# A change to a kernel

A Trainium2 kernel in raw Bass. Each change is traced through the code before it is run; then its result is given, and at the end why.

## The inputs

From the reference program:

~~~python
kernel_name = 'mk_adaln_d1_jaxref_r8_f4a0f6'
~~~

The reference program's inputs, by name, type and shape:

~~~text
L0_attn_x: float32 [2, 1024, 256]
L0_attn_Wq: float32 [256, 2048]
L0_attn_bq: float32 [2048]
L0_attn_Wk: float32 [256, 2048]
L0_attn_bk: float32 [2048]
L0_attn_Wv: float32 [256, 2048]
L0_attn_bv: float32 [2048]
L0_attn_Wo: float32 [2048, 256]
L0_attn_bo: float32 [256]
L0_ffn_wq_gate: int32 [704, 256]
L0_ffn_s_gate: float32 [704]
L0_ffn_wq_up: int32 [704, 256]
L0_ffn_s_up: float32 [704]
L0_ffn_wq_down: int32 [256, 704]
L0_ffn_s_down: float32 [256]
L0_c: float32 [2, 256]
L0_wmod: float32 [256, 1536]
~~~

## The kernel

This version passes the check below. Parts that the changes do not touch are left out, as marked.

~~~python
from contextlib import ExitStack
import numpy as np
import concourse.bass as bass
from concourse import mybir
F32 = mybir.dt.float32
F32R = mybir.dt.float32r
BF16 = mybir.dt.bfloat16
I32 = mybir.dt.int32
ALU = mybir.AluOpType
ACT = mybir.ActivationFunctionType
AX = mybir.AxisListType.X
P = 128
BATCH, SEQ, DIM = 2, 1024, 256
HEADS, DH = 16, 128
INNER = HEADS * DH
HID = 704
TOK = BATCH * SEQ
KT = DIM // P
NQ = SEQ // P
NTT = TOK // P
CH = 512
NCH = TOK // CH
HM = (HID + P - 1) // P
HLAST = HID - (HM - 1) * P
PAIRS = HEADS // 2
UNITS = 2 * BATCH
TILES = UNITS * NQ
EPS = 1e-5
SCALE = DH ** -0.5
WHOLE = 256.0
ZERO_POINT = 128.0
MASKED = -3.0e38
COL_BQ, COL_BK, COL_BV = 0, HEADS, 2 * HEADS
COL_C = 3 * HEADS
COL_SG = COL_C + BATCH * KT
COL_SU = COL_SG + HM
COL_SD = COL_SU + HM
NCOLS = COL_SD + KT
SROWS = NCOLS - COL_SG
MOD_SA, MOD_CA, MOD_SB, MOD_CB, MOD_GA, MOD_GB = (KT * j for j in range(6))
LATE_PAIRS = [(which, p) for p in range(HM // 2) for which in range(2)]
DOWN_PAIRS = HM // 2
GU = 8
GU_F32 = 4
MOMENTS_AT = {9: 3}
# ... lines 46 to 52 stand in the diff
P_BLOCKS = 18
T_GROUPS = [(t + 4) // 4 for t in ORDER]
T_FIRST = [sum(T_GROUPS[:s]) for s in range(NQ)]
T_UNIT = sum(T_GROUPS)
ALL_UNITS = PAIRS * UNITS
WQ, WK, WV, WO = range(4)
TENSOR_PLAN = """make:K0+ make:Q0+ scores:0 turn:6.0- turn:7.0- scores:1 scores:2 turn:7.1- make:P0- turn:0.0
        make:P1- scores:3 turn:1.0 make:W00- make:K1+ scores:4 turn:1.1 make:W01- turn:2.0 make:Q1+
        make:W10- scores:5 turn:3.0 make:W11- turn:3.1 make:V0 turn:4.0 scores:6 make:V1 turn:5.0 scores:7
        turn:5.1"""
SCALAR_PLAN = """out:K0+ exp:7- turn:6.0- exp:0 split:V out:Q0+ turn:7.0- turn:7.1- high:P0- turn:0.0 exp:1 exp:2
        high:P1- high:K0+ high:Q0+ turn:1.0 out:K1+ turn:1.1 split:K exp:3 turn:2.0 exp:4 out:Q1+ turn:3.0
        split:Q exp:5 turn:3.1 turn:4.0 high:V0 high:K1+ high:V1 turn:5.0 exp:6 split:O turn:5.1 high:Q1+"""
VECTOR_PLAN = """max:0 turn:6.0- turn:7.0- turn:7.1- max:1 low:P0- add:K0+ max:2 turn:0.0 add:Q0+ low:P1- max:3
        sum:W00- turn:1.0 max:4 sum:W01- turn:1.1 turn:2.0 sum:W10- max:5 turn:3.0 sum:W11- add:K1+ turn:3.1
        turn:4.0 max:6 low:V0 add:Q1+ low:V1 max:7 turn:5.0 turn:5.1"""
POOL_PLAN = """rotate:K0+ split:V rotate:Q0+ low:K0+ low:Q0+ rotate:K1+ split:K rotate:Q1+ split:Q low:K1+ low:Q1+
        split:O"""
PLANS_30 = {
    TENSOR_PLAN: """make:K0+ make:Q0+ scores:0 turn:6.0- turn:7.0- scores:1 scores:2 turn:7.1- make:P0- turn:0.0
        make:P1- scores:3 turn:1.0 make:W00- make:K1+ scores:4 turn:1.1 make:W01- turn:2.0 make:Q1+
        make:W10- scores:5 turn:3.0 make:W11- make:L0 turn:3.1 make:L1 turn:4.0 scores:6 make:L2 make:L3 turn:5.0 scores:7
        make:L4 turn:5.1 make:L5""",
    SCALAR_PLAN: """out:K0+ exp:7- turn:6.0- exp:0 out:Q0+ turn:7.0- turn:7.1- float:3 high:P0- turn:0.0 exp:1 exp:2
        high:P1- high:K0+ high:Q0+ turn:1.0 out:K1+ turn:1.1 exp:3 turn:2.0 exp:4 out:Q1+ turn:3.0
        exp:5 turn:3.1 out:L0 turn:4.0 out:L1 high:K1+ out:L2 turn:5.0 out:L3 exp:6 turn:5.1 out:L4 high:Q1+ out:L5""",
    VECTOR_PLAN: """largest:0 max:0 turn:6.0- turn:7.0- turn:7.1- max:1 low:P0- add:K0+ max:2 turn:0.0 add:Q0+ largest:1
        low:P1- max:3 sum:W00- turn:1.0 max:4 sum:W01- turn:1.1 turn:2.0 sum:W10- max:5 turn:3.0 sum:W11- add:K1+ turn:3.1
        turn:4.0 max:6 largest:2 add:Q1+ max:7 turn:5.0 turn:5.1"""}
PLANS_31 = {
    TENSOR_PLAN: """make:K0+ make:Q0+ scores:0 turn:6.0- turn:7.0- scores:1 scores:2 turn:7.1- make:P0- turn:0.0
        make:P1- scores:3 turn:1.0 make:W00- make:X scores:4 turn:1.1 make:W01- make:D0 turn:2.0
        make:W10- scores:5 turn:3.0 make:W11- turn:3.1 make:D1 turn:4.0 scores:6 make:D2 turn:5.0 scores:7 turn:5.1""",
    SCALAR_PLAN: """out:K0+ exp:7- turn:6.0- exp:0 out:Q0+ turn:7.0- turn:7.1- high:P0- turn:0.0 exp:1 exp:2
        high:P1- turn:1.0 turn:1.1 exp:3 out:D0 turn:2.0 exp:4 turn:3.0
        exp:5 normal:0 turn:3.1 out:D1 turn:4.0 normal:1 exp:6 normal:2 turn:5.0 out:D2 turn:5.1 normal:3""",
    VECTOR_PLAN: """max:0 turn:6.0- turn:7.0- turn:7.1- max:1 low:P0- max:2 turn:0.0 largest:3
        low:P1- max:3 sum:W00- turn:1.0 width:X max:4 sum:W01- turn:1.1 moments:0 turn:2.0 sum:W10- max:5 turn:3.0
        sum:W11- newton:0 turn:3.1 turn:4.0 max:6 max:7 turn:5.0 turn:5.1"""}
ENDING = {
    TENSOR_PLAN: """turn:6.0- make:H0 turn:7.0- make:H1 turn:7.1- make:P0- make:P1- ffn:0 make:W00- make:W01- ffn:1
# ... lines 94 to 101 stand in the diff
def unit_plan(plan, u):
    out = []
    last = {ALL_UNITS - 3: UNIT_29, ALL_UNITS - 2: PLANS_30, ALL_UNITS - 1: PLANS_31, ALL_UNITS: ENDING}
    plan = last.get(u, {}).get(plan, plan)
    for token in plan.split():
        what, name = token.rstrip("+-").split(":")
        v = u + {"+": 1, "-": -1}.get(token[-1], 0)
        if what == "split":
            which = "QKVO".index(name)
            n = v // UNITS + (which != WO)
            if v % UNITS == (0 if which == WO else 2) and n < PAIRS and v < ALL_UNITS:
# ... lines 113 to 119 stand in the diff
                out.append((what, v, ("qk", v, int(name[0] == "K"), int(name[1]))))
            elif v == ALL_UNITS and what in ("make", "out") and name[1] == "0":
                out.append((what, v, ("gate", "KQ".index(name[0]))))
        elif name[0] == "V":
            piece = ("v", 2 * (v // UNITS) + 1 + v % UNITS // 2, v % 2 * 2 + int(name[1]))
            if v >= 0 and piece[1] < 2 * PAIRS:
                out.append((what, v, piece))
        elif v == -1 and name[0] == "P":
            out.append((what, v, ("v", 0, 2 + int(name[1]))))
        elif 0 <= v < ALL_UNITS:
            if name[0] == "P":
                out.append((what, v, ("pv", v, int(name[1]))))
            elif name[0] == "W":
                out.append((what, v, ("wo", v, int(name[1]), int(name[2]))))
            else:
                out.append((what, v, tuple(int(x) for x in name.split("."))))
    return out
FIRST_QK = [("qk", 0, 1, 0), ("qk", 0, 0, 0), ("qk", 0, 1, 1), ("qk", 0, 0, 1)]
FIRST_V = [("v", 0, 0), ("v", 0, 1)]
BEFORE_LOOP = FIRST_QK + FIRST_V + [piece for what, _, piece in unit_plan(TENSOR_PLAN, 0) if what == "make"]
PIECES = FIRST_QK + FIRST_V + [piece for u in range(ALL_UNITS + 1) for what, _, piece in unit_plan(TENSOR_PLAN, u)
                               if what == "make"]
PIECE_AT = {piece: n for n, piece in enumerate(PIECES)}
RANK = {piece: sum(other[0] == piece[0] for other in PIECES[:n]) for piece, n in PIECE_AT.items()}
PER_PASS = {"qk": 4 * UNITS, "v": 2 * UNITS, "pv": 2 * UNITS, "wo": 4 * UNITS, "gate": 0, "late": 0, "down": 0, "h": 0, "width": 0}
PIECES_PER_PASS = sum(PER_PASS.values())
class Span:
    def __init__(self, first, last, i=None):
        self.i = i
        self.units = range(first, last) if i is None else range(first + UNITS, last + UNITS)
    def work(self, plan):
        return [x for u in self.units for x in unit_plan(plan, u)]
    def count(self, n, per_round):
        return n if self.i is None else self.i * per_round + (n - per_round)
    def pieces(self, piece):
        return self.count(PIECE_AT[piece] + 1, PIECES_PER_PASS)
    def rank(self, piece, more=0):
        return self.count(RANK[piece] + more, PER_PASS[piece[0]])
    def bank(self, piece):
        return PIECE_AT[piece] % 2
    def before(self, piece):
        n = PIECE_AT[piece]
        return PIECES[n - 2] if n >= 2 else None
    def tiles(self, u, step):
        return self.count(u * NQ + step, TILES)
    def passes(self, n):
        return self.count(n, 1)
    def groups(self, u, step, more=0):
        return self.count(u * T_UNIT + T_FIRST[step] + more, UNITS * T_UNIT)
def unit_batch(u):
    return u // 2 % BATCH
def build(nc, x, wq, bq, wk, bk, wv, bv, wo, bo, wq_gate, s_gate, wq_up, s_up, wq_down, s_down, c, wmod,
          cos, sin, out):
    with ExitStack() as ctx:
        def sem(name):
            return ctx.enter_context(nc.semaphore(name))
        base = (nc.sbuf_base + 31) // 32 * 32
        KB = 1024
        A_HTH, A_HTL, A_Y = 0, 16 * KB, 32 * KB
        A_QK, A_V, A_PT = 48 * KB, 80 * KB, 112 * KB
        A_W, A_ROPE, A_RAW, A_P, A_SMALL = 148 * KB, 172 * KB, 188 * KB, 194 * KB, 194 * KB + 512 * P_BLOCKS
# ... lines 181 to 191 left out
        y = at("y", A_Y, [P, NTT, DIM], F32)
# ... lines 193 to 200 left out
        wo_hi = at("wo_hi", A_WO, [P, 2, DIM], F32R)
        wo_lo = at("wo_lo", A_WO + 2 * KB, [P, 2, DIM], F32R)
# ... lines 203 to 209 left out
        wo_raw = at("wo_raw", A_RAW + 4 * KB, [P, 2, DIM], F32)
# ... lines 211 to 225 left out
        newton = small("newton", [P, NTT], F32)
# ... lines 227 to 230 left out
        x_in = at("x_in", A_QK, [P, NTT, DIM], F32)
        wmod_a = at("wmod_a", A_QK + 24 * KB, [P, KT, 4, DIM], F32)
        xn = at("xn", A_PT, [P, NTT, DIM], F32)
        h32 = at("h32", A_PT + 28 * KB, [P, 4, CH], F32)
        wmod_g = at("wmod_g", A_V + 8 * KB, [P, KT, 2, DIM], F32)
        wo_all = at("wo_all", A_Y, [P, HEADS, DIM], F32)
# ... lines 237 to 241 left out
        bo_wide = at("bo_wide", A_P + 1536, [P, DIM], F32)
        x2 = at("x2", A_QK, [P, NTT, DIM], F32)
        int_main = [at("int_gate", A_HTH, [P, 4, DIM], I32), at("int_up", A_HTH + 8 * KB, [P, 4, DIM], I32)]
        f_main = [at("f_gate", A_HTH, [P, 4, DIM], F32), at("f_up", A_HTH + 8 * KB, [P, 4, DIM], F32)]
        int_rest = at("int_rest", A_HTL, [P, 2, HM - 4, DIM], I32)
        f_rest = at("f_rest", A_HTL, [P, 2, HM - 4, DIM], F32)
# ... lines 248 to 251 left out
        wd_hi = at("wd_hi", A_W, [P, HM, DIM], F32R)
        wd_full = at("wd_full", A_QK + 16 * KB, [P, HM, DIM], F32)
        h2_32 = [at("h2_32a", A_HTH + 4 * KB, [P, 2, CH], F32), at("h2_32b", A_HTH + 12 * KB, [P, 2, CH], F32),
                 at("h2_32c", A_V + 8 * KB, [P, 2, CH], F32), at("h2_32d", A_V + 12 * KB, [P, 2, CH], F32)]
        g_row = [at("ga_row", A_V + 22 * KB, [P, BATCH, DIM], F32), at("gb_row", A_QK + 22 * KB, [P, BATCH, DIM], F32)]
        xn2 = [at("xn2_0", A_HTL + 4 * KB, [P, 4, DIM], F32), at("xn2_1", A_HTL + 12 * KB, [P, 4, DIM], F32),
               at("xn2_2", A_V + 24 * KB, [P, 4, DIM], F32), at("xn2_3", A_V + 28 * KB, [P, 4, DIM], F32)]
        gu = [at("gu_a", A_ROPE + 11 * KB, [P, 2, CH], F32), at("gu_b", A_PT + 32 * KB, [P, 2, CH], F32)]
# ... lines 260 to 267 left out
        largest = small("largest", [P, 7], F32)
        largest_rest, largest_last = largest[:, 2:4], largest[:, 4:6]
# ... lines 270 to 304 left out
        dve_chain = sem("dve_chain")
# ... lines 306 to 314 left out
        piece_made = sem("piece_made")
        y_added = sem("y_added")
# ... lines 317 to 329 left out
        g_ready = sem("g_ready")
        ints_ready = [sem(f"int_{x}_ready") for x in ("gate", "up", "rest", "down")]
        x2_in_ready = [sem(f"x2_in_ready{n}") for n in range(NCH)]
        x2_ready = sem("x2_ready")
# ... lines 334 to 358 left out
        wmod_t = wmod.rearrange("(k p) (j d) -> p k j d", p=P, d=DIM)
# ... lines 360 to 374 left out
        def gu_at(n, size):
            return gu[n % GU_F32 // 2][0:size, n % 2, :]
# ... lines 377 to 388 left out
        def _(sp):
# ... lines 390 to 397 left out
            def load_mod(j, part, done):
                sp.dma_start(wmod_a[:, :, j, :], wmod_t[:, :, part, :]).then_inc(done, 16)
# ... lines 400 to 414 left out
            def swap_halves(ps, piece):
# ... lines 416 to 418 left out
                half = DH // 2
                for a, b in ((0, half), (half, 0)):
                    sp.dma_start(dst[a:a + half, q, :], src[b:b + half, q, :])\
# ... lines 422 to 443 left out
            sp.dma_start(bo_wide[:, :], bo.rearrange("(a n) -> a n", a=1).broadcast_to([P, DIM]))\
# ... lines 445 to 449 left out
            for j, part in enumerate((2, 5)):
                sp.dma_start(wmod_g[:, :, j, :], wmod_t[:, :, part, :]).then_inc(wmod_b_ready, 16)
# ... lines 452 to 456 left out
            sp.wait_ge(piece_made, PIECE_AT[("qk", ALL_UNITS - 3, 0, 1)] + 1)
# ... lines 458 to 462 left out
            run(Span(ALL_UNITS - 3, ALL_UNITS - 2))
# ... lines 464 to 466 left out
            run(Span(ALL_UNITS - 2, ALL_UNITS - 1))
            def load_x2(n):
                sp.dma_start(x2[:, 4 * n:4 * n + 4, :], x_t[:, 4 * n:4 * n + 4, :]).then_inc(x2_in_ready[n], 16)
            sp.wait_ge(scores_ready, (ALL_UNITS - 1) * NQ)
            load_x2(0)
            load_x2(1)
            sp.wait_ge(scores_ready, ALL_UNITS * NQ)
# ... lines 474 to 480 left out
        def _(pool):
            pool.memset(s_rows[:, :], 0.0).then_inc(zeroed, 1)
            pool.memset(largest[:, :], 0.0).then_inc(largest_cleared, 1)
# ... lines 484 to 494 left out
            def rotate(ps, piece):
                q, chunk = RANK[piece] % 2, piece[3]
                pool.wait_ge(swapped_ready[q], ps.count((RANK[piece] - 4) // 2 * 32 + 32, PER_PASS["qk"] // 2 * 32))
                cs = slice(chunk * CH, chunk * CH + CH)
                pool.tensor_tensor(swapped[:, q, :], swapped[:, q, :], sin_sb[:, cs], ALU.mult)
                pool.tensor_tensor(straight[:, q, :], straight[:, q, :], cos_sb[:, cs], ALU.mult).then_inc(rotated, 1)
# ... lines 501 to 504 left out
                pool.tensor_tensor(lo, rope_buffers(piece)[0][:, RANK[piece] % 2, :], hi.bitcast(F32), ALU.subtract)\
                    .then_inc(qk_ready, 1)
            w_low(WK, 0)
            w_low(WQ, 0)
            w_low(WV, 0)
            pool.wait_ge(tables_ready, 32)
            for n, piece in enumerate(FIRST_QK):
                buf = rope_buffers(piece)[1][:, n % 2, :]
                pool.wait_ge(first_swapped[n], 32)
                pool.tensor_tensor(buf, buf, sin_sb[:, piece[3] * CH:piece[3] * CH + CH], ALU.mult).then_inc(rotated, 1)
            def run(ps):
                for what, x, piece in ps.work(POOL_PLAN):
                    if what == "rotate":
                        rotate(ps, piece)
                    elif what == "low":
                        qk_low(ps, piece)
                    else:
                        w_low(x, ps.passes(piece))
            run(Span(0, 1))
            with pool.Fori(0, LAST) as i:
                run(Span(1, 1 + UNITS, i))
            run(Span(1 + LAST * UNITS, ALL_UNITS + 1))
            def residual(n, half):
                part = (slice(None), slice(4 * n, 4 * n + 4), slice(None))
                if half == 0:
                    pool.wait_ge(x2_in_ready[n], 16)
                    pool.tensor_tensor(y[part], y[part], g_row[0][:, n // 2, None, :].broadcast_to([P, 4, DIM]), ALU.mult)\
                        .then_inc(pool_chain, 1)
                else:
                    pool.wait_ge(pool_chain, 3 + n)
                    pool.tensor_tensor(x2[part], x2[part], y[part], ALU.add).then_inc(x2_ready, 1)
            pool.wait_ge(g_ready, 1)
            pool.wait_ge(y_added, 1 + 4 * (ALL_UNITS - 2))
            for n in range(NCH // 2):
                residual(n, 0)
                residual(n, 1)
            def late_high(n):
                which, first, size = late_span(n)
                pool.wait_ge(late_full, n + 1)
                pool.tensor_copy(wg_hi[which][:, :, first:first + size], wg_full[which][:, :, first:first + size])\
                    .then_inc(late_ready, 1)
            def down_high(n):
                pool.wait_ge(down_full, n + 1)
                if n < DOWN_PAIRS - 1:
                    ins = pool.tensor_copy(wd_hi[:, 2 * n:2 * n + 2, :], wd_full[:, 2 * n:2 * n + 2, :])
                else:
                    pool.tensor_copy(wd_hi[:, 2 * n, :], wd_full[:, 2 * n, :])
                    ins = pool.tensor_copy(wd_hi[0:HLAST, 2 * n + 1, :], wd_full[0:HLAST, 2 * n + 1, :])
                ins.then_inc(down_ready, 1)
            def h2_low(n):
                pool.wait_ge(h2_hi_ready, n + 1)
                part = (slice(None), n % KT, slice(n // KT * CH, n // KT * CH + CH))
                pool.tensor_tensor(hT_lo[part], h2_at(n), hT_hi[part].bitcast(F32), ALU.subtract).then_inc(h2_ready, 1)
            for n in range(len(LATE_PAIRS)):
                late_high(n)
            down_high(0)
            h2_low(0)
# ... lines 562 to 579 stand in the diff
        @block.scalar
        def _(act):
            def w_high(j):
                raw, hi, _ = w_buffers[j]
                nc.scalar.activation(hi, raw, ACT.Copy).then_inc(w_hi_ready[j], 1)
            def qk_out(ps, piece):
                _, unit, which, _ = piece
                q = RANK[piece] % 2
                act.wait_ge(piece_made, ps.pieces(piece))
                if RANK[piece] >= 4:
                    act.wait_ge(qk_ready, ps.rank(piece, -1))
                act.nop(nofuse=True)
                head = ps.count(unit // UNITS * 2 + unit % 2, 2)
                bias = (bq_s if which == 0 else cols[:, COL_BK:COL_BK + HEADS])[:, bass.ds(head, 1)]
                nc.scalar.activation(rope_buffers(piece)[0][:, q, :], ps_r[:, ps.bank(piece), :], ACT.Identity, bias=bias,
                                     scale=SCALE if which == 0 else 1.0).then_inc(straight_ready, 1)
            def gate_out(ps, piece):
                act.wait_ge(piece_made, ps.pieces(piece))
                nc.scalar.activation(g_row[piece[1]][:, :, :],
                                     ps_r[:, ps.bank(piece), :].rearrange("p (b n) -> p b n", b=BATCH), ACT.Copy)\
                    .then_inc(g_ready, 1)
            def qk_high(ps, piece):
                _, unit, which, chunk = piece
                act.wait_ge(qk_sum, ps.rank(piece, 1))
                hi, _ = qk_at(unit % 2, which, chunk * CH, CH)
                nc.scalar.activation(hi, rope_buffers(piece)[0][:, RANK[piece] % 2, :], ACT.Copy).then_inc(qk_hi_ready, 1)
            def v_high(ps, piece):
                _, pb, j = piece
                act.wait_ge(piece_made, ps.pieces(piece))
                nc.scalar.activation(v_hi[:, pb % BATCH, 2 * j:2 * j + 2, :],
                                     ps_r[:, ps.bank(piece), :].rearrange("p (t n) -> p t n", t=2),
                                     ACT.Copy).then_inc(v_hi_ready, 1)
            def o_high(ps, piece):
                act.wait_ge(piece_made, ps.pieces(piece))
                nc.scalar.activation(o_hi[:, piece[2], :], ps_r[:, ps.bank(piece), :], ACT.Copy).then_inc(o_hi_ready, 1)
            def col_out(first, size, n):
                act.wait_ge(cols_turned, n)
                nc.scalar.activation(cols[:, first:first + size], ps_s[:, 0, COLS_BANK[n - 1]:COLS_BANK[n - 1] + size],
                                     ACT.Copy).then_inc(cols_ready, 1)
            def mod_out(n):
                act.wait_ge(mod_made, n + 1)
                first, last = ((MOD_SA, MOD_SB), (MOD_SB, MOD_GB + KT))[n]
                nc.scalar.activation(mod[:, first:last, :],
                                     ps_s[:, 1, CH * n:CH * n + (last - first) * BATCH].rearrange("p (j b) -> p j b", b=BATCH),
                                     ACT.Copy).then_inc(mod_ready, 1)
            def roots(n, tiles):
                act.wait_ge(var_ready, n)
                nc.scalar.activation(root[:, tiles], var[:, tiles], ACT.Sqrt).then_inc(root_ready, 1)
            def h_out(n):
                k, b = n % KT, n // KT // 2
                act.wait_ge(xn_turned, n + 1)
                if n >= 4:
                    act.wait_ge(hT_ready, n - 3)
                src, shift, gain = ps_t[:, n % 2, :], mod[:, k, b:b + 1], mod[:, KT + k, b:b + 1]
                nc.scalar.activation(h32[:, n % 4, :], src, ACT.Identity, bias=shift, scale=gain)
                nc.scalar.activation(hT_hi[:, k, n // KT * CH:n // KT * CH + CH], src, ACT.Identity, bias=shift,
                                     scale=gain).then_inc(hhi_ready, 1)
# ... lines 637 to 639 left out
            roots(1, slice(0, NTT // 2))
# ... lines 641 to 651 left out
            for n, piece in enumerate(FIRST_QK):
                qk_out(Span(0, 0), piece)
                if n == 2:
                    roots(2, slice(NTT // 2, NTT))
# ... lines 656 to 680 left out
            def to_float(which):
# ... lines 682 to 684 left out
                elif which == 2:
# ... lines 686 to 696 left out
            def down_out(ps, piece):
# ... lines 698 to 702 left out
                else:
                    nc.scalar.activation(wd_full[:, 2 * n, :], ps_r[:, bank, 0:DIM], ACT.Copy)
                    ins = nc.scalar.activation(wd_full[0:HLAST, 2 * n + 1, :], ps_r[0:HLAST, bank, DIM:2 * DIM], ACT.Copy)
                ins.then_inc(down_full, 1)
            def normal(t):
                act.wait_ge(rstd2_ready, t // 4 + 1)
                nc.scalar.activation(xn2[t // 4][:, t % 4, :], x2[:, t, :], ACT.Identity, bias=shift_x2[:, t:t + 1],
# ... lines 710 to 746 left out
            def do(ps, what, x, piece):
                if what == "exp":
                    exponentials(ps, x, *piece)
                elif what == "turn":
                    turn_out(ps, x, *piece)
                elif what == "split":
                    split_weights(ps, x, piece)
                elif what == "float":
                    to_float(*piece)
                elif what == "normal":
                    normal(*piece)
                elif what == "tanh":
                    gate_tanh(*piece)
                elif what == "gu":
                    gu_high(*piece)
                elif what == "out":
# ... lines 763 to 771 left out
            run(Span(1 + LAST * UNITS, ALL_UNITS + 1))
            for n in range(HM, NCH * HM):
                gate_tanh(n)
                gu_high(n - 1)
                if n in NORMAL_AT:
                    for t in range(4):
                        normal(4 * NORMAL_AT[n] + t)
                for j in TURN_AT.get(n, ()):
# ... lines 780 to 782 left out
        def _(dve):
            linked = [0]
            def link(ins):
                linked[0] += 1
                ins.then_inc(dve_chain, 1)
                dve.wait_ge(dve_chain, linked[0])
            norms = [0]
            def norm(src, dst, tiles, tile_ready, done):
                moments(src, tiles, tile_ready)
                reciprocal_roots(tiles)
                normalise(src, dst, tiles, done)
            def moments(src, tiles, tile_ready):
# ... lines 795 to 798 left out
                link(last)
                for t in tiles:
                    last = nc.vector.bn_aggr(mv[:, t, :], bn[:, t, :])
                link(last)
                part = slice(tiles[0], tiles[-1] + 1)
                nc.vector.tensor_scalar(var[:, part], mv[:, part, 1], EPS, None, ALU.add).then_inc(var_ready, 1)
            def reciprocal_roots(tiles):
                part = slice(tiles[0], tiles[-1] + 1)
                norms[0] += 1
                dve.wait_ge(root_ready, norms[0])
                link(nc.vector.reciprocal(rstd[:, part], root[:, part]))
                link(nc.vector.tensor_tensor(newton[:, part], rstd[:, part], rstd[:, part], ALU.mult))
                link(nc.vector.tensor_tensor(newton[:, part], newton[:, part], var[:, part], ALU.mult))
                link(nc.vector.tensor_scalar(newton[:, part], newton[:, part], -0.5, 1.5, ALU.mult, ALU.add))
                link(nc.vector.tensor_tensor(rstd[:, part], rstd[:, part], newton[:, part], ALU.mult))
            def normalise(src, dst, tiles, done):
                for t in tiles:
                    ins = nc.vector.tensor_scalar(dst(t), src[:, t, :], mv[:, t, 0:1], rstd[:, t:t + 1],
                                                  ALU.subtract, ALU.mult)
# ... lines 818 to 820 left out
            link(nc.vector.scalar_tensor_tensor(silu_c[:, :], tanh_c[:, :], 1.0, cols[:, COL_C:COL_SG], ALU.add, ALU.mult))
            nc.vector.tensor_scalar(silu_c[:, :], silu_c[:, :], 0.5, None, ALU.mult).then_inc(silu_ready, 1)
            norm(x_in, lambda t: xn[:, t, :], range(NTT // 2), lambda n: dve.wait_ge(x_ready[n], 16), xn_ready)
            def gains(n):
                part = (slice(None), slice((MOD_CA, MOD_CB)[n], (MOD_CA, MOD_CB)[n] + KT), slice(None))
                dve.wait_ge(mod_ready, n + 1)
                nc.vector.tensor_scalar(mod[part], mod[part], 1.0, None, ALU.add).then_inc(gain_ready, 1)
            gains(0)
            dve.wait_ge(cols_ready, 2)
            nc.vector.tensor_scalar(bq_s[:, :], cols[:, COL_BQ:COL_BQ + HEADS], SCALE, None, ALU.mult).then_inc(bq_ready, 1)
            def h_low(n):
                dve.wait_ge(hhi_ready, n + 1)
                part = (slice(None), n % KT, slice(n // KT * CH, n // KT * CH + CH))
                nc.vector.tensor_tensor(hT_lo[part], h32[:, n % 4, :], hT_hi[part].bitcast(F32), ALU.subtract)\
# ... lines 835 to 838 left out
            def qk_add(ps, piece):
# ... lines 840 to 842 left out
                nc.vector.tensor_tensor(here[:, q, :], here[:, q, :], there[:, q, :], ALU.add).then_inc(qk_sum, 1)
            def v_low(ps, piece):
                _, pb, j = piece
                dve.wait_ge(v_hi_ready, ps.rank(piece, 1))
                part = (slice(None), pb % BATCH, slice(2 * j, 2 * j + 2), slice(None))
                nc.vector.tensor_tensor(v_lo[part], ps_r[:, ps.bank(piece), :].rearrange("p (t n) -> p t n", t=2),
                                        v_hi[part].bitcast(F32), ALU.subtract).then_inc(v_ready, 1)
# ... lines 850 to 854 left out
            def cosine(n):
                buf = rope_buffers(FIRST_QK[n])[0][:, n % 2, :]
                dve.wait_ge(first_swapped[n], 32)
                link(nc.vector.tensor_tensor(buf, buf, cos_sb[:, FIRST_QK[n][3] * CH:FIRST_QK[n][3] * CH + CH], ALU.mult))
# ... lines 859 to 864 left out
            dve.wait_ge(tables_ready, 32)
            cosine(0)
            cosine(1)
            qk_add(Span(0, 0), FIRST_QK[0])
            for piece in FIRST_V:
                v_low(Span(0, 0), piece)
            cosine(2)
            qk_add(Span(0, 0), FIRST_QK[1])
            first_low(0)
            cosine(3)
            qk_add(Span(0, 0), FIRST_QK[2])
            first_low(1)
            dve.wait_ge(wo_all_ready, 32)
            dve.wait_ge(attn_bias_made, 1)
            nc.vector.tensor_tensor(y[:, 0, :], ps_s[:, 0, CH:CH + DIM], bo_wide[:, :], ALU.add)\
                .then_inc(attn_bias_ready, 1)
            h_low(GROUPS4 // 2)
            qk_add(Span(0, 0), FIRST_QK[3])
            first_low(2)
            h_low(GROUPS4 // 2 + 1)
            first_low(3)
            for n in range(GROUPS4 // 2 + 2, GROUPS4):
                h_low(n)
            dve.wait_ge(attn_bias_ready, 1)
            nc.vector.tensor_copy(y[:, 1:NTT, :], y[:, 0, None, :].broadcast_to([P, NTT - 1, DIM])).then_inc(y_added, 1)
            dve.wait_ge(mask_ready, 1)
            gains(1)
            dve.wait_ge(cols_ready, 3)
            nc.vector.tensor_scalar(half_sg[:, :], cols[:, COL_SG:COL_SG + HM], 0.5, None, ALU.mult)
            nc.vector.scalar_tensor_tensor(half_sgu[:, :], cols[:, COL_SU:COL_SU + HM], 0.5, cols[:, COL_SG:COL_SG + HM],
                                           ALU.mult, ALU.mult)
            gates, scaled = mod[:, MOD_GA:MOD_GB + KT, :], mod[:, MOD_GB:MOD_GB + KT, :]
            nc.vector.tensor_scalar(sign[:, :, :], gates, 0.0, 2.0, ALU.is_ge, ALU.mult)
            link(nc.vector.scalar_tensor_tensor(magnitude[:, :, :], gates, -1.0, gates, ALU.mult, ALU.max))
            link(nc.vector.tensor_scalar(magnitude[:, :, :], magnitude[:, :, :], 0.25, None, ALU.max))
            link(nc.vector.scalar_tensor_tensor(gates, sign[:, :, :], -1.0, magnitude[:, :, :], ALU.add, ALU.mult))
            nc.vector.tensor_tensor(scaled, scaled, cols[:, COL_SD:COL_SD + KT, None].broadcast_to([P, KT, BATCH]),
                                    ALU.mult).then_inc(gates_ready, 1)
            def turn_low(ps, u, step, j):
                t = ORDER[step]
                k0, k1 = groups_of(t)[j]
                dve.wait_ge(pT_hi_ready, ps.groups(u, step, j + 1))
                nc.vector.tensor_tensor(
                    turned_at(t, k0, k1)(pT_lo),
                    ps_t[:, (T_FIRST[step] + j) % 2, 0:(k1 - k0) * P].rearrange("p (k q) -> p k q", q=P),
                    turned_at(t, k0, k1)(pT_hi).bitcast(F32), ALU.subtract).then_inc(pT_ready, 1)
            def wo_add(ps, piece):
                _, u, chunk, j = piece
                if j == 0:
                    nc.vector.reciprocal(inv_sum[:, u % 2, 4 * chunk:4 * chunk + 4],
                                         row_sum[:, u % 2, 4 * chunk:4 * chunk + 4]).then_inc(inv_ready, 1)
                    dve.wait_ge(inv_ready, ps.count(RANK[piece] // 2 + 1, PER_PASS["wo"] // 2))
                dve.wait_ge(piece_made, ps.pieces(piece))
                for s in range(2):
                    t = 4 * chunk + 2 * j + s
                    tt = unit_batch(u) * NQ + t
                    ins = nc.vector.scalar_tensor_tensor(
# ... lines 922 to 927 stand in the diff
                for t in tiles:
                    last = nc.vector.bn_stats(bn[:, t, :], x2[:, t, :])
                link(last)
                for t in tiles:
                    last = nc.vector.bn_aggr(mv[:, t, :], bn[:, t, :])
                link(last)
                part = slice(tiles[0], tiles[-1] + 1)
                link(nc.vector.tensor_scalar(var[:, part], mv[:, part, 1], EPS, None, ALU.add))
            def x2_roots(n):
                part = slice(4 * n, 4 * n + 4)
                root_of = guess[:, part].bitcast(F32)
                link(nc.vector.tensor_scalar(guess[:, part], var[:, part].bitcast(I32), 1, None, ALU.arith_shift_right))
                link(nc.vector.tensor_scalar(guess[:, part], guess[:, part], -1.0, float(0x5f3759df), ALU.mult, ALU.add))
                for step in range(3):
                    link(nc.vector.scalar_tensor_tensor(newton[:, part], root_of, -0.5, root_of, ALU.mult, ALU.mult))
                    link(nc.vector.tensor_tensor(newton[:, part], newton[:, part], var[:, part], ALU.mult))
                    link(nc.vector.scalar_tensor_tensor(rstd[:, part] if step == 2 else root_of, newton[:, part], 1.5, root_of,
                                                        ALU.add, ALU.mult))
                nc.vector.scalar_tensor_tensor(shift_x2[:, part], mv[:, part, 0], -1.0, rstd[:, part], ALU.mult, ALU.mult)\
                    .then_inc(rstd2_ready, 1)
            def row_max(ps, u, step):
                t = ORDER[step]
                dve.wait_ge(scores_ready, ps.tiles(u, step + 1))
                dve.nop(nofuse=True)
                n_keys = (t + 1) * P
                rows = ps_s[:, step % 2, 0:n_keys]
                nc.vector.tensor_tensor_reduce(rows, rows, mask_wide[:, SEQ - n_keys:SEQ], -1.0, -MASKED, ALU.add, ALU.min,
                                               accum_out=neg_max[:, t:t + 1]).then_inc(max_ready, 1)
            def weights_max(which):
                dve.wait_ge(largest_cleared, 1)
                dve.wait_ge(wf_ready[which], 1)
                if which < 2:
                    nc.vector.tensor_reduce(largest[:, which:which + 1], f_main[which][:, :, :].rearrange("p m d -> p (m d)"),
                                            AX, ALU.max, apply_absolute_value=True)
                elif which == 2:
                    nc.vector.tensor_reduce(largest_rest[:, :], f_rest[:, :, 0, :], AX, ALU.max, apply_absolute_value=True)
                    nc.vector.tensor_reduce(largest_last[0:HLAST, :], f_rest[0:HLAST, :, 1, :], AX, ALU.max,
                                            apply_absolute_value=True)
                else:
                    link(nc.vector.tensor_reduce(largest[:, 6:7], f_down[:, :, :].rearrange("p k h -> p (k h)"), AX, ALU.max,
                                                 apply_absolute_value=True))
                    nc.vector.tensor_reduce(largest_of[:, :], largest[:, :], AX, ALU.max).then_inc(largest_ready, 1)
            def weights_width(ps, piece):
                dve.wait_ge(piece_made, ps.pieces(piece))
                link(nc.vector.tensor_reduce(largest_all[:, :], ps_r[0:1, ps.bank(piece), 0:P], AX, ALU.max))
                nc.vector.tensor_scalar(wide[:, :], largest_all[:, :], WHOLE, None, ALU.is_gt).then_inc(wide_ready, 1)
            def gate_times_up(n):
                m = n % HM
                size = P if m < HM - 1 else HLAST
                dve.wait_ge(tanh_g_ready, n + 1)
                link(nc.vector.scalar_tensor_tensor(silu_g[0:size, n % 2, :], tanh_g[0:size, n % 2, :], 1.0,
                                                    ps_s[0:size, n % 2, 0:CH], ALU.add, ALU.mult))
                dve.wait_ge(up_made, n + 1)
                if n >= GU_F32:
                    dve.wait_ge(gu_split, n - GU_F32 + 1)
                nc.vector.scalar_tensor_tensor(gu_at(n, size), ps_s[0:size, n % 2, CH:2 * CH],
                                               half_sgu[0:size, m:m + 1], silu_g[0:size, n % 2, :], ALU.mult, ALU.mult)\
                    .then_inc(gu_ready, 1)
            def do(ps, what, x, piece):
                if what == "max":
                    row_max(ps, x, *piece)
                elif what == "largest":
                    weights_max(*piece)
                elif what == "turn":
                    turn_low(ps, x, *piece)
                elif what == "moments":
# ... lines 994 to 999 stand in the diff
                    gate_times_up(*piece)
                else:
                    {"qk": qk_add, "v": v_low, "pv": o_low, "wo": wo_add}[piece[0]](ps, piece)
            def run(ps):
                for work in ps.work(VECTOR_PLAN):
                    do(ps, *work)
            run(Span(0, 1))
            with dve.Fori(0, LAST) as i:
                run(Span(1, 1 + UNITS, i))
            run(Span(1 + LAST * UNITS, ALL_UNITS + 1))
            def finish(first, size, src):
                part = (slice(None), slice(first, first + size), slice(None))
                link(nc.vector.tensor_tensor(src, src, g_row[1][:, first // NQ, None, :].broadcast_to([P, size, DIM]), ALU.mult))
                ins = nc.vector.tensor_tensor(y[part], src, x2[part], ALU.add)
                ins.then_inc(out_ready, size)
            for n in range(HM, NCH * HM):
                m = n % HM
                gate_times_up(n)
                if n in MOMENTS_AT:
                    x2_moments(MOMENTS_AT[n])
                if n in NEWTON_AT:
                    x2_roots(NEWTON_AT[n])
                if m in (1, 2):
                    j = n // HM * 2 - 2 + m - 1
                    dve.wait_ge(g_ready, 2)
                    dve.wait_ge(down_made, j + 1)
                    finish(2 * j, 2, ps_r[:, j % 2, :].rearrange("p (t n) -> p t n", t=2))
            for j in range(4):
                dve.wait_ge(down_made, (NCH - 1) * 2 + j + 1)
                finish(NTT - 4 + j, 1, (ps_r, ps_t)[j // 2][:, j % 2, None, 0:DIM])
        @block.tensor
        def _(pe):
            def three(out, stationary, moving, first, last):
                (shi, slo), (mhi, mlo) = stationary, moving
                nc.tensor.matmul(out, shi, mhi, start=first, stop=False)
                nc.tensor.matmul(out, shi, mlo, start=False, stop=False)
                return nc.tensor.matmul(out, slo, mhi, start=False, stop=last)
            def two(out, stationary, moving, first, last):
                (shi, slo), (mhi, mlo) = stationary, moving
                nc.tensor.matmul(out, shi, mhi, start=first, stop=False)
                if mlo is None:
                    return nc.tensor.matmul(out, slo, mhi, start=False, stop=last)
                return nc.tensor.matmul(out, shi, mlo, start=False, stop=last)
            def wait_bank(ps, piece):
                old = ps.before(piece)
                if old is None:
                    return
                if old[0] == "qk":
                    pe.wait_ge(straight_ready, ps.rank(old, 1))
                elif old[0] == "v":
                    pe.wait_ge(v_ready, ps.rank(old, 1))
                elif old[0] == "pv":
                    pe.wait_ge(o_ready, ps.rank(old, 1))
                elif old[0] == "gate":
                    pe.wait_ge(g_ready, ps.rank(old, 1))
                elif old[0] == "late":
                    pe.wait_ge(late_full, old[1] + 1)
                elif old[0] == "down":
                    pe.wait_ge(down_full, old[1] + 1)
                elif old[0] == "h":
                    pe.wait_ge(h2_hi_ready, old[1] + 1)
                elif old[0] == "width":
                    pe.wait_ge(wide_ready, 1)
                else:
                    pe.wait_ge(y_added, ps.rank(old, 2))
# ... lines 1065 to 1068 left out
            def make(ps, piece):
# ... lines 1070 to 1078 left out
                elif piece[0] == "v":
# ... lines 1080 to 1087 left out
                elif piece[0] == "pv":
# ... lines 1089 to 1101 left out
                elif piece[0] == "late":
# ... lines 1103 to 1110 left out
                elif piece[0] == "down":
                    pe.wait_ge(wf_ready[3], 1)
                    for m in (2 * piece[1], 2 * piece[1] + 1):
                        size = P if m < HM - 1 else HLAST
                        for k in range(KT):
                            at_ = m % 2 * DIM + k * P
                            ins = nc.tensor.transpose(dst[0:size, at_:at_ + P], f_down[:, k, m * P:m * P + size], ident[:, :])
                elif piece[0] == "width":
                    pe.wait_ge(largest_ready, 1)
                    ins = nc.tensor.transpose(dst[0:1, 0:P], largest_of[:, :], ident[:, :])
                elif piece[0] == "h":
# ... lines 1122 to 1125 left out
                elif piece[0] == "gate":
                    pe.wait_ge(gates_ready, 1)
                    for b in range(BATCH):
                        for k in range(KT):
                            column = mod[:, (MOD_GA, MOD_GB)[piece[1]] + k, b:b + 1]
                            ins = nc.tensor.matmul(dst[:, b * DIM + k * P:b * DIM + k * P + P],
                                                   column.broadcast_to([P, P]), ident[:, :], start=True, stop=True)
                else:
# ... lines 1134 to 1138 left out
                    for s in range(2):
                        q0 = (2 * j + s) * P
                        ins = three(dst[:, s * DIM:s * DIM + DIM],
# ... lines 1142 to 1144 left out
            def scores(ps, u, step):
# ... lines 1146 to 1149 left out
                elif u * NQ + step == 1:
# ... lines 1151 to 1160 left out
            def turn(ps, u, step, j):
# ... lines 1162 to 1217 left out
            for h in range(HEADS):
                ins = nc.tensor.matmul(ps_s[:, 0, CH:CH + DIM], cols[:, COL_BV + h:COL_BV + h + 1].broadcast_to([P, P]),
# ... lines 1220 to 1227 left out
            def do(ps, what, x, piece):
                if what == "scores":
                    scores(ps, x, *piece)
                elif what == "turn":
                    turn(ps, x, *piece)
# ... lines 1233 to 1239 left out
            pe.wait_ge(v_ready, sum(piece[0] == "v" for piece in BEFORE_LOOP))
            pe.wait_ge(straight_ready, sum(piece[0] == "qk" for piece in BEFORE_LOOP))
            with pe.Fori(0, LAST) as i:
                run(Span(1, 1 + UNITS, i))
            run(Span(1 + LAST * UNITS, ALL_UNITS))
# ... lines 1245 to 1252 left out
            def down(n, j, wide_weights):
                pe.wait_ge(gu_split, n * HM + HM)
                if n == 0:
                    pe.wait_ge(y_added, 1 + 4 * ALL_UNITS)
# ... lines 1257 to 1259 left out
                for s in range(2):
                    for m in range(HM):
                        ins = down_part(ps_r[:, j, s * DIM:s * DIM + DIM], 2 * j + s, n, m, wide_weights)
# ... lines 1263 to 1272 left out
            def gate_up(n, wide_weights):
# ... lines 1274 to 1279 left out
                if n < 2:
                    pe.wait_ge(exp_ready, (ALL_UNITS - 1) * NQ + 7 + n)
# ... lines 1282 to 1294 left out
            def chunks(wide_weights):
                ending = Span(ALL_UNITS, ALL_UNITS + 1)
                for what, x, piece in ending.work(TENSOR_PLAN):
                    if what == "ffn":
# ... lines 1299 to 1301 left out
                for n in range(HM, NCH * HM):
                    chunk, m = divmod(n, HM)
                    gate_up(n, wide_weights)
                    for j in TURN_AT.get(n, ()):
# ... lines 1306 to 1312 left out
                outs = [ps[:, j, 0:DIM] for ps in (ps_r, ps_t) for j in range(2)]
# ... lines 1314 to 1334 left out
def kernel(**inputs):
# ... lines 1336 to 1344 left out
    out = nc.dram_tensor("out_0", (BATCH, SEQ, DIM), F32, kind="ExternalOutput").ap()
# ... lines 1346 to 1348 left out
~~~

## The check

Each version is built for the chip and then run in the instruction-level simulator with its race detector on. The run must end, and the outputs must be finite and agree with the reference within bounds. A version can fail by a data race, a semaphore race, a deadlock, NaN or inf, wrong values, a read of memory that it has not written, or a refusal by the build. The simulator fills memory that was never written with NaN and refuses most reads of bytes that still belong to an earlier tile.

## Change 1, to the kernel above

~~~diff
--- before.py
+++ after.py
@@ -46,7 +46,6 @@
 NEWTON_AT = {6: 2, 11: 3}
 NORMAL_AT = {8: 2, 13: 3}
 TURN_AT = {9: (4,), 10: (5,), 14: (6,), 15: (7,)}
-RESIDUAL_AT = {1: ((2, 0), (2, 1)), 6: ((3, 0),), 7: ((3, 1),)}
 OUT_TILES = [(2 * n, 2) for n in range(NTT // 2 - 2)] + [(n, 1) for n in range(NTT - 4, NTT)]
 ORDER = [0, 7, 1, 6, 2, 5, 3, 4]
 P_AT = [0, 1, 9, 11, 0, 3, 9, 13]
@@ -94,8 +93,8 @@
         make:W10- make:W11- ffn:2 ffn:3 make:H2 ffn:4 make:H3 ffn:5""",
     SCALAR_PLAN: """exp:7- turn:6.0- turn:7.0- turn:7.1- out:H0 out:H1 high:P0- normal:4 normal:5 normal:6 normal:7 high:P1- tanh:0
         tanh:1 gu:0 tanh:2 gu:1 tanh:3 gu:2 out:H2 tanh:4 gu:3 out:H3 tanh:5 gu:4""",
-    VECTOR_PLAN: """moments:1 turn:6.0- turn:7.0- turn:7.1- newton:1 low:P0- low:P1- ffn:0 sum:W00- sum:W01- ffn:1
-        sum:W10- sum:W11- ffn:2 ffn:3 ffn:4 moments:2 ffn:5"""}
+    VECTOR_PLAN: """moments:1 turn:6.0- turn:7.0- turn:7.1- newton:1 low:P0- low:P1- ffn:0 sum:W00- sum:W01- residual:2 ffn:1
+        sum:W10- sum:W11- ffn:2 residual:3 ffn:3 ffn:4 moments:2 ffn:5"""}
 UNIT_29 = {SCALAR_PLAN: """out:K0+ exp:7- turn:6.0- exp:0 out:Q0+ turn:7.0- turn:7.1- high:P0- turn:0.0 exp:1 float:0 exp:2
         high:P1- high:K0+ high:Q0+ turn:1.0 float:1 out:K1+ turn:1.1 exp:3 turn:2.0 exp:4 out:Q1+ float:2 turn:3.0
         exp:5 turn:3.1 turn:4.0 high:V0 high:K1+ high:V1 turn:5.0 exp:6 turn:5.1 high:Q1+"""}
@@ -113,7 +112,7 @@
                 out.append((what, which, n))
         elif name[0] in "LDHX":
             out.append((what, v, ({"L": "late", "D": "down", "H": "h", "X": "width"}[name[0]], int(name[1:] or 0))))
-        elif what in ("float", "largest", "moments", "newton", "normal", "ffn", "tanh", "gu"):
+        elif what in ("float", "largest", "moments", "newton", "normal", "ffn", "tanh", "gu", "residual"):
             out.append((what, v, (int(name),)))
         elif name[0] in "KQ":
             if 1 <= v < ALL_UNITS:
@@ -562,18 +561,12 @@
             down_high(1)
             h2_low(1)
             down_high(2)
-            def residual_of(n, half):
-                if half == 0:
-                    pool.wait_ge(y_added, 1 + 4 * (ALL_UNITS - 1) + 2 * (n - 1))
-                residual(n, half)
             for n in range(NCH * HM):
                 size = P if n % HM < HM - 1 else HLAST
                 for j in ((2, 3) if n == 3 else TURN_AT.get(n - 1, ())):
                     h2_low(j)
                 if n in NEWTON_AT:
                     pool.wait_ge(rstd2_ready, NEWTON_AT[n] + 1)
-                for part in RESIDUAL_AT.get(n, ()):
-                    residual_of(*part)
                 pool.wait_ge(gu_hi_ready, n + 1)
                 pool.tensor_tensor(gu_lo[0:size, n % GU, :], gu_at(n, size), gu_hi[0:size, n % GU, :].bitcast(F32),
                                    ALU.subtract).then_inc(gu_split, 1)
@@ -922,6 +915,14 @@
                         y[:, tt, :], ps_r[:, ps.bank(piece), s * DIM:s * DIM + DIM], inv_sum[:, u % 2, t:t + 1],
                         y[:, tt, :], ALU.mult, ALU.add)
                 ins.then_inc(y_added, 1)
+            def x2_residual(n):
+                part = (slice(None), slice(4 * n, 4 * n + 4), slice(None))
+                dve.wait_ge(x2_in_ready[n], 16)
+                dve.wait_ge(g_ready, 1)
+                dve.wait_ge(y_added, 1 + 4 * (ALL_UNITS - 1) + 2 * (n - 1))
+                dve.wait_ge(x2_ready, n)
+                link(nc.vector.tensor_tensor(y[part], y[part], g_row[0][:, n // 2, None, :].broadcast_to([P, 4, DIM]), ALU.mult))
+                nc.vector.tensor_tensor(x2[part], x2[part], y[part], ALU.add).then_inc(x2_ready, 1)
             def x2_moments(n):
                 tiles = range(4 * n, 4 * n + 4)
                 dve.wait_ge(x2_ready, n + 1)
@@ -994,6 +995,8 @@
                     x2_moments(*piece)
                 elif what == "newton":
                     x2_roots(*piece)
+                elif what == "residual":
+                    x2_residual(*piece)
                 elif what == "width":
                     weights_width(ps, piece)
                 elif what == "ffn":
~~~

### Trace

1. Hunks in order.
 - RESIDUAL_AT is deleted.
 - ENDING's vector plan gains `residual:2` after `sum:W01-` and `residual:3` after `ffn:2`.
 - unit_plan accepts the word "residual".
 - The Pool loop loses `residual_of`, with its waits on y_added, x2_in_ready[2..3] and pool_chain and its x2_ready increments.
 - Vector gains `x2_residual(n)`: it touches y, x2 and g_row[0], waits on x2_in_ready, g_ready, y_added, x2_ready and dve_chain, and increments x2_ready.
 - Vector's `do` gains a branch for it.

2. Constants: NTT = 16, NCH = 4, HM = 6, HLAST = 64, UNITS = 4, ALL_UNITS = 32.

3. Parsing. `residual:2` gives what = "residual", name = "2". It is not a split, and "2" is not in "LDHX", so the extended list catches it and emits ("residual", 32, (2,)). PIECES comes from TENSOR_PLAN only, so no bank parity or RANK moves. In `do` the new branch calls x2_residual(2), which is defined before the plan runs. Pool's printed uses of RESIDUAL_AT are all gone. Lines left out are untouched and cannot be searched for the name.

4. Does the y_added wait match the sums already issued? The semaphore gets 1 from the first broadcast copy and 1 per wo_add, four per unit. Units 0 to 30 bring it to 125; W00 and W01 of unit 31 bring it to 127. x2_residual(2) waits for 1 + 4*31 + 2*1 = 127. With n = 3 the wait is 1 + 124 + 4 = 129, reached after W10 and W11, which stand before `ffn:2 residual:3`. All increments sit on earlier instructions of the same queue, whose own waits do not need the residual. Neither wait can be stuck.

5. Are those the right tiles? unit_batch(31) = 15 % 2 = 1, so tt = 8 + t. Chunk 0 covers tiles 8 to 11, which is slice 4n..4n+4 for n = 2; chunk 1 covers 12 to 15, n = 3. The gate row index n // 2 = 1 is batch 1. Units 30 and 31 are the last of batch 1, so after these counts no further addition touches the tiles.

6. Same-engine hazards on Vector. The Trainium skill's VectorE page says DRAIN does not make a same-engine read-after-write safe. The multiply reads y last written by wo_add: the y_added wait covers it. The add reads y written by the multiply: `link(...)` waits on dve_chain between them. linked[0] is a Python counter, so a link inside a Fori body would be wrong; but both residuals are in unit 32, run by `Span(1 + LAST * UNITS, ALL_UNITS + 1)` outside the loop. The later bn_stats reads x2 after `dve.wait_ge(x2_ready, n + 1)`: 3 for moments 2, and 4 for moments 3 at n = 9.

7. Can x2_ready be met by different increments? Pool makes 1 and 2 in program order, the second add after the first. x2_residual(2) waits for 2 before its increment to 3, and x2_residual(3) waits for 3 before going to 4. Waits for 1 and 2 (moments 0 and 1) precede any Vector increment in program order. Values 3 and 4 have one possible source each. No ambiguity follows.

8. Does the x2 data arrive, and can the load depend on Vector going on? SP issues load_x2(0) and (1), then waits `scores_ready, ALL_UNITS * NQ` = 256. The loads for n = 2 and 3 lie in lines 474 to 480, left out. The printed wait asks for scores of unit 31, which TensorE issues before unit 32; Vector has passed their maxima by then. On printed lines there is no cycle. Each load has its own semaphore, waited to 16, the full count.

9. Pool's removed waits, one by one: y_added 127 before n = 1, y_added 129 before n = 6, x2_in_ready[2] and [3], pool_chain 5 and 6. Did gu_lo or hT_lo writes lean on them? gu_lo(n) follows gu_hi_ready n+1, from ScalarE after gu_ready n+1, from Vector after gate_times_up(n). For n = 1 that is `ffn:1`, after W01's sum, and its link wait follows y_added 127. For n ≥ 2 it is after W11 in the plan, and TensorE's `ffn:2` is after all wo matmuls. The ordering once carried by y_added is thus already carried, earlier than n = 6. gu_lo's address is in left-out lines, but this ordering holds wherever it sits. h2_low waits h2_hi_ready, independent of the removed waits.

10. pool_chain. residual(0,1) waits 3 and residual(1,1) waits 4; nothing printed after them waits on pool_chain, so the missing two increments starve nobody.

11. Circular waits in the tail. Vector at gate_times_up(6) needs gu_split 3; Pool reaches that at n = 2 with no Vector dependency beyond gu_ready 3. Pool at n = 6 needs rstd2_ready 3, made by x2_roots(2) after gate_times_up(6). x2_ready 4 is now met before `ffn:3` and needs no progress of Pool's gu_lo loop. No cycle forms.

12. Other users of the bytes. y tiles 8 to 15 are rewritten only by `finish`, on the same queue far later and after moments' x2_ready waits. ScalarE's normal reads x2 after rstd2_ready, which follows moments 2 or 3. ga_row occupies A_V + 22..24 KB; xn2_2 starts at 24 KB and h2_32d ends at 16 KB, so it is clear of both. wd_full starts at A_QK + 16 KB, where x2's 16 KB ends. Pool's own multiplies touch tiles 0 to 7 only.

13. Operand legality. Both instructions are fp32 SBUF tensor_tensor, all starting at partition 0, so the different-quadrant hang is excluded. Shapes are [128,4,256] with a step-0 broadcast of the gate row, the form `finish` uses on Vector. No PSUM is involved. The arithmetic is the same product and sum in fp32, so values should not move.

14. PSUM bank release for wo pieces is by y_added, incremented for W00 and W01 before `residual:2` and for W10 and W11 behind it, before `residual:3`, so TensorE is only delayed.

15. Weighing: no fault was found. The riskiest new access is the multiply reading y just after the last wo_add. It is closed by `dve.wait_ge(y_added, 1 + 4 * (ALL_UNITS - 1) + 2 * (n - 1))`, with link closing the next read. What remains open is the unseen SP lines holding the loads. The forecast is a pass.

Verdict before the run: it passes the check (chance of passing: 92 in 100).

### Result

The version passed the check. It also gave the right result on a Trainium2 chip.

## Why change 1 passed

A near version failed with a data race:

~~~text
RaceCondition: Single-core race (core 0)
READ(y_51) without proper synchronization with prior op WRITE(y_51) which is DVE instruction #1606, but this READ is only synchronized with DVE instructions through #1605.
Prior Instruction I-3010 : DVE TensorScalarPtr wait:S[piece_made]>=395 out=[dt.float32@y_51_set+2048:[[4096, 128], [1, 256]]] in=[dt.float32@ps_r_set:[[1024, 128], [1, 256]], dt.float32@inv_sum_88_set+8:[[16, 128], [1, 1]], dt.float32@y_51_set+2048:[[4096, 128], [1, 256]]] op0=AluOpType.mult reverse0=False op1=AluOpType.add reverse1=False apply_transpose=False is_tensor_scalar_addr=False is_scalar_tensor_tensor=True is_tensor_tensor_scan=False negate_second_output=False 
[cut]
~~~

From that version to this one:

~~~diff
--- before.py
+++ after.py
@@ -920,4 +920,5 @@
                 dve.wait_ge(x2_in_ready[n], 16)
                 dve.wait_ge(g_ready, 1)
+                dve.wait_ge(y_added, 1 + 4 * (ALL_UNITS - 1) + 2 * (n - 1))
                 dve.wait_ge(x2_ready, n)
                 link(nc.vector.tensor_tensor(y[part], y[part], g_row[0][:, n // 2, None, :].broadcast_to([P, 4, DIM]), ALU.mult))
~~~

Moving the last two residual steps to Vector puts the multiply in `x2_residual` on the queue of the `wo_add` writes that produce its input: right behind them at n = 2, and with `ffn:2` between at n = 3. Program order on one queue does not complete those writes: the Trainium skill's VectorE page says DRAIN does not make a same-engine read-after-write safe, and the checker applies that rule.

The line that holds is `dve.wait_ge(y_added, 1 + 4 * (ALL_UNITS - 1) + 2 * (n - 1))`. It waits for 127 at n = 2 and 129 at n = 3, exactly the counts after `sum:W01-` and `sum:W11-`. The `link` then covers the add's read of y.

The near version lacked only that line. Its message names the DVE write `y_51_set+2048`, which is tile 8 (2048 / 256), with `inv_sum_88_set+8`, the odd-unit row at t = 0: the first addition of unit 31. The unsynchronised READ is likely the n = 2 multiply, as the message does not print it. Being covered only through #1605 fits the `inv_ready` wait after W00's `reciprocal`, the last wait that covered Vector's own work; W01 has j = 1 and takes none.

On Pool the same multiply had the y_added wait in `residual_of`, so it had to travel with the work.

The trace in hindsight. The forecast was right. Steps 4 and 6 decided it: the counts 127 and 129, and the y_added wait as cover for the multiply's read of y. Step 15 named that access and line as the riskiest, and the near run confirms both. Steps 8 and 10 rested partly on left-out lines: the loads of x2 for n = 2 and 3, and unseen users of pool_chain. Step 9 argued the placement of gu_lo by ordering alone, since its address is not printed. The pass, in the simulator and in the chip run, settles that the loads arrive and that no wait starves.

To carry over. When work moves onto the engine that produces its input, check that a semaphore wait that covers the last producing write moves with it, with the count reached at its new place, or that an explicit drain stands between; on Vector, queue order replaces neither.
